# A change to a kernel

A Trainium2 kernel in raw Bass. Each change is traced through the code before it is run; then its result is given, and at the end why.

## The inputs

The reference program's inputs, by name, type and shape:

~~~text
x: float32 [8, 256, 128]
ctx_1024: float32 [8, 512, 128]
mask_1x1xSxS2_ff0: float32 [1, 1, 256, 512]
L0_xattn_Wq: float32 [128, 128]
L0_xattn_Wk: float32 [128, 128]
L0_xattn_Wv: float32 [128, 128]
L0_xattn_Wo: float32 [128, 128]
L0_ffn_gate_w: float32 [16, 128]
L0_ffn_bias_e: float32 [16]
L0_ffn_up_w: float32 [16, 64, 128]
L0_ffn_down_w: float32 [16, 128, 64]
L0_ffn_shared_up: float32 [256, 128]
L0_ffn_shared_down: float32 [128, 256]
L1_xattn_W: float32 [128, 256]
L1_xattn_b: float32 [128]
L1_ffn_w_router: float32 [128, 8]
L1_ffn_w_up: float32 [7, 128, 512]
L1_ffn_w_gate: float32 [7, 128, 512]
L1_ffn_w_down: float32 [7, 512, 128]
L1_ffn_ws_up: float32 [128, 512]
L1_ffn_ws_gate: float32 [128, 512]
L1_ffn_ws_down: float32 [512, 128]
L2_xattn_Wq: float32 [128, 128]
L2_xattn_bq: float32 [128]
L2_xattn_Aq: float32 [16, 128]
L2_xattn_Bq: float32 [128, 16]
L2_xattn_Wf: float32 [256, 128]
L2_xattn_bf: float32 [256]
L2_xattn_Af: float32 [16, 128]
L2_xattn_Bf: float32 [256, 16]
L2_xattn_Wp: float32 [128, 128]
L2_xattn_bp: float32 [128]
L2_xattn_Ap: float32 [16, 128]
L2_xattn_Bp: float32 [128, 16]
L2_ffn_gate: float32 [128, 8]
L2_ffn_experts_w1: float32 [8, 128, 512]
L2_ffn_experts_w2: float32 [8, 512, 128]
L2_ffn_experts_w3: float32 [8, 128, 512]
L3_xattn_Wq: float32 [128, 128]
L3_xattn_bq: float32 [128]
L3_xattn_Wk: float32 [128, 128]
L3_xattn_bk: float32 [128]
L3_xattn_Wv: float32 [128, 128]
L3_xattn_bv: float32 [128]
L3_xattn_Wo: float32 [128, 128]
L3_xattn_bo: float32 [128]
L3_ffn_expert_sel: float32 [64, 128]
L3_ffn_keys: float32 [64, 128, 128]
L3_ffn_values: float32 [64, 128, 128]
~~~

## The kernel

This version passes the check below. Parts that the changes do not touch are left out, as marked.

~~~python
from contextlib import ExitStack
import numpy as np
import concourse.bass as bass
from concourse import mybir
F32 = mybir.dt.float32
BF16 = mybir.dt.bfloat16
F16 = mybir.dt.float16
I32 = mybir.dt.int32
U32 = mybir.dt.uint32
ACT = mybir.ActivationFunctionType
ALU = mybir.AluOpType
AX = mybir.AxisListType
ds = bass.ds
P = 128
B = 8
# ... lines 16 to 24 left out
PARTS = 3
# ... lines 26 to 30 left out
E_GATED = 8
# ... lines 32 to 35 left out
REGION = N
TABLE3 = E3 * REGION + E3 * P
ZEROS = 2048
ZERO_PIECES = 17
ROUTED_SCALE = 2.5
L0_AT = E_GATED * GATED_COLS
ZERO_AT = L0_AT + 2 * 10 * P + 16
IOTA_AT, TRI_AT, PART_AT, BEFORE_AT, FIELD_AT, CONSTS = 0, 64, 192, 193, 209, 213
class Count:
    def __init__(self, eng, sem, base=0):
        self.eng, self.sem, self.base, self.n = eng, sem, base, 0
# ... lines 47 to 49 left out
    def wait(self):
        self.eng.wait_ge(self.sem, self.base + self.n)
# ... lines 52 to 54 left out
class Core:
    def __init__(self, nc, ctx):
# ... lines 57 to 70 left out
        self.rstd = self.sb("rstd", [P, NT], F32)
        self.shift = self.sb("shift", [P, NT], F32)
        self.ctx_sum = self.sb("ctx_sum", [P, B], F32)
        self.const = self.sb("const", [P, CONSTS], F32)
        self.w0_in, self.w1_in, self.w2_in, self.w3_in = (self.sem(f"w{n}_in") for n in range(4))
        self.rows_zero = self.sem("rows_zero")
        self.norm = {n: self.sem("norm_" + n) for n in ("stats", "var", "std", "by_dve", "by_act", "turned", "kept")}
        self.scattered, self.back_in = self.sem("scattered"), [self.sem(f"back_in{k}") for k in range(8)]
# ... lines 79 to 84 stand in the diff
        at = slice(tile, tile + 1) if isinstance(tile, int) else ds(tile, 1)
        return self.nc.vector.bn_stats(self.stats[:, at, :].rearrange("p o s -> p (o s)"), self.x[:, at, :].rearrange("p o d -> p (o d)"))
    def sb(self, name, shape, dt):
        return self.ctx.enter_context(self.nc.sbuf_tensor(name, shape, dt))
    def sem(self, name):
        return self.ctx.enter_context(self.nc.semaphore(name))
class Phase:
# ... lines 92 to 95 left out
    def sb(self, name, shape, dt):
        return self.buffers.enter_context(self.c.nc.sbuf_tensor(self.tag + name, shape, dt))
    def sem(self, name):
        s = self.signals.enter_context(self.c.nc.semaphore(self.tag + name))
        self.sems.append(s)
        return s
# ... lines 102 to 104 left out
def zero_used(c, sp):
    numbers = sorted(s.num for phase in c.used for s in phase.sems)
    while numbers:
        first = last = numbers.pop(0)
        while numbers and numbers[0] == last + 1:
            last = numbers.pop(0)
        sp.sem_clear(range(first, last + 1))
# ... lines 112 to 115 left out
def need(eng, sem, n):
    if not isinstance(n, int) or n > 0:
        eng.wait_ge(sem, n)
def norm_phase(c, n):
# ... lines 120 to 122 left out
    by = {0: ("by_dve", 3), 1: ("by_dve", 3), 2: ("by_dve", 3), 3: ("by_act", 1)}
    def tiles_of(name):
        return [t for t in range(NT) if by[t % 4][0] == name]
    with nc.Block() as block:
# ... lines 127 to 144 left out
        def _(act):
# ... lines 146 to 148 left out
            for t in tiles_of("by_act"):
                nc.scalar.activation(c.xn[:, t, :], c.x[:, TPB + t, :], ACT.Identity, bias=c.shift[:, t:t + 1],
# ... lines 151 to 163 left out
def background(c, layer, arg, sp, i):
    if layer == 0:
        cols, rows = L0_AT // 8, TABLE // 8
        sp.dma_start(c.wa[:, ds(cols * i, cols)], arg["f1_w"][:, ds(cols * i, cols)]).then_inc(c.w1_in, 16)
        zeros = c.wa[:, ZERO_AT:ZERO_AT + 1024].unsqueeze(1).to_broadcast([P, rows // 1024, 1024])
        sp.dma_start(c.rows_in[ds(rows * i, rows), :].rearrange("(p n r) d -> p n (r d)", p=P, r=8), zeros).then_inc(c.rows_zero, 16)
    else:
        if i < 2:
            cols = E_GATED * GATED_COLS // 8
            sp.wait_ge(c.rows3_zero, 16 * ZERO_PIECES)
            sp.dma_start(c.wb[:, cols * (6 + i):cols * (7 + i)], arg["f2_w"][:, cols * (6 + i):cols * (7 + i)]).then_inc(c.w2_in, 16)
        cols = 2 * P * E3 // 8
        sp.dma_start(c.wa[:, ds(cols * i, cols)], arg["f3_w"][:, ds(cols * i, cols)]).then_inc(c.w3_in, 16)
def attention_phase(c, layer, arg):
    nc = c.nc
    causal = layer == 2
    keys = 2 * P if causal else CTX
    kt_n = keys // P
    NA = NB = 1 if causal else 2
    SPAN = 384 if causal else 1024
    scale = float(D) ** -0.5
    tag = f"a{layer}_"
    with Phase(c, tag) as ph:
        sb, sem = ph.sb, ph.sem
# ... lines 188 to 204 left out
        k_dram = nc.dram_tensor(tag + "k_dram", [2, SLOTS, P, keys], BF16)
        q_dram = nc.dram_tensor(tag + "q_dram", [2, SLOTS, P, TOK], BF16)
# ... lines 207 to 210 left out
            E = sb("E", [P, EBUFS, SPAN], F32)
# ... lines 212 to 237 left out
        loaded, mask_in = sem("loaded"), sem("mask_in")
# ... lines 239 to 244 left out
        full_k, full_q, full_v = sem("full_k"), sem("full_q"), sem("full_v")
# ... lines 246 to 257 left out
        def reach(eng, s, n):
            if n > 0:
                eng.wait_ge(s, n)
# ... lines 261 to 265 left out
        def q_slots(b, first, n):
            return q_dram[b % 2, first:first + n].rearrange("s r k -> r s k"), q_part[:, 0:n, :]
# ... lines 268 to 275 left out
        with nc.Block() as block:
            @block.sync
            def _(sp):
                def load_ctx(b):
                    sp.dma_start(ctxT[:, b % 2, :], arg["ctxT"][:, b, 0:keys]).then_inc(ctx_in[b % 2], 16)
                def k_out(b):
                    reach(sp, parts_k, b + 1)
                    for first, n, part in ((0, 3, 0), (3, 2, 1), (5, 1, 2)):
                        sp.dma_start(k_dram[b % 2, first:first + n].rearrange("s r k -> r s k"),
                                     k_part[:, part:part + 1, :].to_broadcast([P, n, keys])).then_inc(out_k, 16)
                def q_out(b):
                    reach(sp, parts_q, b + 1)
                    for first, n in ((0, 3), (3, 2), (5, 1)):
                        sp.dma_start(*q_slots(b, first, n)).then_inc(out_q, 16)
                def parts_out(b, first=False):
                    for g in range(2):
                        reach(sp, stack[b % 2][g], 64 * (b // 2))
                    if first:
# ... lines 294 to 313 left out
                if causal:
                    load_ctx(0)
                    sp.dma_start(w[:, :, :], arg["a2_w"]).then_inc(loaded, 16)
                    sp.dma_start(lora_a[:, :, :], arg["a2_lora_a"]).then_inc(loaded, 16)
                    sp.dma_start(lora_b[:, :, :], arg["a2_lora_b"]).then_inc(loaded, 16)
                    sp.dma_start(bias_qk[:, :], arg["a2_bias_qk"]).then_inc(loaded, 16)
                    sp.dma_start(bias_row[:, :, :], arg["a2_bias_row"]).then_inc(loaded, 16)
                    sp.dma_start(bias_v[:, :], arg["a2_bias_v"]).then_inc(loaded, 16)
                    load_ctx(1)
                else:
                    xs = arg["x"].rearrange("b (t p) d -> p (b t) d", p=P)
                    sp.dma_start(c.x[:, TPB:TPB + 4, :], xs[:, 0:4, :]).then_inc(x_in[0], 16)
                    sp.dma_start(w[:, :, :], arg["a0_w"]).then_inc(loaded, 16)
# ... lines 327 to 338 left out
                parts_out(1, first=True)
# ... lines 340 to 346 left out
                for i in range(B):
# ... lines 348 to 360 left out
                    background(c, layer, arg, sp, i)
# ... lines 362 to 463 left out
            def _(dve):
# ... lines 465 to 472 left out
                def normalise_x(tiles, n):
                    first, last = tiles[0], tiles[-1] + 1
# ... lines 475 to 477 left out
                    rstd = c.rstd[:, first:last]
                    nc.vector.tensor_scalar(rstd, c.mean_var[:, first:last, 1], EPS, None, ALU.add).then_inc(var, 1)
                    dve.wait_ge(std, n + 1)
                    nc.vector.reciprocal(rstd, c.std[:, first:last]).then_inc(var, 1)
# ... lines 482 to 583 left out
            def _(act):
# ... lines 585 to 594 left out
                def keep_k(b):
# ... lines 596 to 598 left out
                    bias = bias_qk[:, 1:2] if causal else 0.0
                    nc.scalar.activation(k_part[:, 0, :], misc[:, 0:keys], ACT.Identity, bias=bias)
                    nc.scalar.activation(k_full[:, :], misc[:, 0:keys], ACT.Identity, bias=bias).then_inc(full_k, 1)
                def keep_q(b, bank=misc):
# ... lines 603 to 605 left out
                    bias = bias_q[:, :] if causal else 0.0
                    nc.scalar.activation(q_part[:, 0, :], bank[:, 0:TOK], ACT.Identity, bias=bias, scale=scale)
                    nc.scalar.activation(q_full[:, :], bank[:, 0:TOK], ACT.Identity, bias=bias, scale=scale).then_inc(full_q, 1)
                def keep_v(b, bank=misc):
                    reach(act, proj_v, b + 1)
                    reach(act, pv_done, GROUPS * (b - 1))
                    nc.scalar.copy(V[:, b % 2, :, :, 0:D], bank[:, 0:keys].rearrange("k (t h d) -> k t h d", t=kt_n, h=H)).then_inc(full_v, 1)
# ... lines 613 to 633 left out
                if causal:
                    act.wait_ge(loaded, LOADS)
                    nc.scalar.mul(bias_q[:, :], bias_qk[:, 0:1], scale).then_inc(bias_scaled, 1)
                    nc.scalar.activation(bias_vv[:, :], c.ident[:, :], ACT.Identity, bias=bias_v[:, :], scale=0.0).then_inc(bias_scaled, 1)
# ... lines 638 to 644 left out
                for first, n in ((0, 3), (3, 2), (5, 1)):
                    nc.scalar.dma_start(*q_slots(0, first, n)).then_inc(out_q, 16)
# ... lines 647 to 685 left out
            def _(pe):
# ... lines 687 to 736 left out
                def weigh_v(b, g, k):
                    G = GROUPS * b + g
                    n = H * b + 4 * g + 4
                    if k == 0:
                        reach(pe, cut_done if causal else exp_done, n if causal else NB * n)
                        reach(pe, full_v, b + 1)
                        reach(pe, norm_done, G - 1)
                    for m in range(4):
                        h = 4 * g + m
                        first = P * k if causal else 0
                        at = 2 * P * k if causal else TOK * k
                        last = nc.tensor.matmul(o_bank[G % 2][32 * m:32 * m + PVC, first:TOK], V[:, b % 2, k, h, :],
                                                E[:, h % EBUFS, at:at + TOK - first], start=(k == 0), stop=(k == kt_n - 1))
# ... lines 750 to 791 left out
                def program(masked):
# ... lines 793 to 810 left out
                    reach(pe, full_v, 1)
                    heads_together(masked, 0, 0, 0, H - LAG)
                    for i in range(B):
                        for h in range(1, H + 1):
# ... lines 815 to 840 left out
                            if h == 9 and i > 0:
                                reach(pe, full_v, min(i + 2, B))
# ... lines 843 to 846 left out
                            if h == LAG + 9 and i + 1 < B:
                                reach(pe, full_v, i + 2)
# ... lines 849 to 860 left out
                pe.wait_ge(loaded, LOADS)
# ... lines 862 to 892 left out
                        program(True)
                    with pe.Else():
                        program(False)
        release_used(c)
CHUNK = 512
NC = N // CHUNK
# ... lines 899 to 909 stand in the diff
    order = list(range(weighted, tiles)) + list(range(weighted))
    RB = 3 if gate else 12
    r = ph.sb("relu", [P, RB, CHUNK], F32)
    prod = ph.sb("prod", [P, 2, CHUNK], F32)
    hT = hidden[:, 0:2 * tiles * CHUNK].rearrange("p (b i t) -> p b i t", b=2, i=tiles)
    up_bank, side_bank, down_bank = c.bank[0:2], c.bank[2:4], c.bank[4:6]
    sides = tiles if gate else weighted
    up_done, side_done, act_done, prod_done, h_done = (ph.sem(n) for n in ("up_done", "side_done", "act_done", "prod_done", "h_done"))
    down_done, x_done = ph.sem("down_done"), ph.sem("x_done")
# ... lines 919 to 926 left out
    with nc.Block() as block:
        @block.sync
        def _(sp):
            router.loads(sp)
        @block.tensor
        def _(pe):
            def up_product(q, k):
                n, i = tiles * q + k, order[k]
                need(pe, act_done if not gate else prod_done, n - 1)
                rhs = c.xnT[:, CHUNK * (first + q):CHUNK * (first + q + 1)]
                nc.tensor.matmul(up_bank[n % 2][:, :], up[i], rhs, start=True, stop=True).then_inc(up_done, 1)
            def side_product(q, k):
# ... lines 939 to 941 left out
                rhs = c.xnT[:, CHUNK * (first + q):CHUNK * (first + q + 1)]
# ... lines 943 to 945 left out
                else:
                    lhsT, rows = router.scale_rows(i, q)
# ... lines 948 to 956 left out
            router.pe(pe)
            for q in range(chunks):
                if q == 0 and not gate:
                    for k in range(tiles):
                        up_product(q, k)
                    router.pe_weights(pe)
# ... lines 963 to 970 left out
        def _(act):
            router.act(act)
            for q in range(chunks):
                for k in range(tiles):
                    n = tiles * q + k
                    if gate:
                        act.wait_ge(side_done, n + 1)
                        need(act, h_done, n + 1 - RB)
                        nc.scalar.activation(r[:, n % RB, :], side_bank[n % 2][:, :], ACT.Silu).then_inc(act_done, 1)
                    else:
# ... lines 981 to 987 stand in the diff
        def _(dve):
            def add_to_x(q):
                dve.wait_ge(down_done, q + 1)
                xs = c.x[:, TPB + TPC * (first + q):TPB + TPC * (first + q + 1), :]
                nc.vector.tensor_tensor(xs, xs, down_bank[q % 2][:, :].rearrange("p (t d) -> p t d", t=TPC), ALU.add).then_inc(x_done, 1)
                if not gate:
                    dve.wait_ge(x_done, q + 1)
                    for t in range(TPC):
                        c.take_stats(TPB + TPC * (first + q) + t)
            router.dve(dve)
# ... lines 998 to 1015 left out
            router.dve_last(dve)
        @block.gpsimd
        def _(pool):
            router.pool(pool)
            if not gate:
                for q in range(chunks):
                    for k in range(tiles):
                        n, m = tiles * q + k, side_number(q, k)
                        need(pool, down_done, q - 1)
                        if m is None:
                            pool.wait_ge(act_done, n + 1)
                            first = r[:, n % RB, :]
                        else:
                            pool.wait_ge(prod_done, m + 1)
                            first = prod[:, m % 2, :]
                        nc.gpsimd.tensor_tensor(hT[:, q % 2, order[k], :], first, r[:, n % RB, :], ALU.mult).then_inc(h_done, 1)
class Router0:
    def __init__(self, c, ph, arg):
        self.c, self.arg = c, arg
        self.w = c.wa[:, L0_AT + 2 * HID0 * P:L0_AT + 2 * HID0 * P + E0]
        sb = ph.sb
        self.bias = sb("bias", [P, E0], F32)
# ... lines 1038 to 1050 left out
        self.weight = sb("weight", [P, NT, E0], F32)
        self.den = sb("den", [P, NT], F32)
        self.part = sb("part", [P, NT, PARTS, E0], BF16)
        self.partT = sb("partT", [PARTS * E0, N], BF16)
        self.loaded, self.logits, self.scored = ph.sem("r_loaded"), ph.sem("r_logits"), ph.sem("r_scored")
        self.step, self.ready = ph.sem("r_step"), ph.sem("r_ready")
        self.turned, self.kept, self.copied = ph.sem("r_turned"), ph.sem("r_kept"), ph.sem("r_copied")
# ... lines 1058 to 1063 stand in the diff
        for t in range(NT):
            last = nc.tensor.matmul(c.bank[7][:, E0 * t:E0 * t + E0], c.xnT[:, P * t:P * t + P], self.w, start=True, stop=True)
        last.then_inc(self.logits, 1)
    def pe_weights(self, pe):
        nc, c = self.c.nc, self.c
        pe.wait_ge(self.ready, 1)
        for t in range(NT):
            out = c.bank[6 + t // 8][:, :].bitcast(BF16)[0:PARTS * E0, P * (t % 8):P * (t % 8) + P]
            last = nc.tensor.transpose(out, self.part[:, t, :, :].rearrange("p m e -> p (m e)"), c.ident_bf[:, :])
            if t % 8 == 7:
                last.then_inc(self.turned, 1)
        pe.wait_ge(self.kept, 2)
        pe.wait_ge(self.copied, 1)
    def scale_rows(self, i, q):
        return self.spread[:, P * i:P * i + P], self.partT[:, CHUNK * q:CHUNK * q + CHUNK]
    def act(self, act):
# ... lines 1080 to 1090 stand in the diff
            act.wait_ge(self.turned, half + 1)
            nc.scalar.copy(self.partT[:, 1024 * half:1024 * half + 1024],
                           c.bank[6 + half][:, :].bitcast(BF16)[0:PARTS * E0, :]).then_inc(self.kept, 1)
    def dve_last(self, dve): pass
    def pool(self, pool):
        self.c.nc.gpsimd.memset(self.c.wb[:, 8 * 1536 - ZEROS:], 0.0).then_inc(self.c.zeros_set, 1)
        pool.wait_ge(self.loaded, 32)
        self.c.nc.gpsimd.tensor_copy(self.spread[:, :], self.spread_f[:, :]).then_inc(self.copied, 1)
    def dve(self, dve):
# ... lines 1100 to 1102 left out
        dve.wait_ge(self.loaded, 32)
        dve.wait_ge(self.scored, 1)
        step.link(v.tensor_tensor(self.sc[:, :, :], self.scores[:, :, :], self.bias[:, :].unsqueeze(1).to_broadcast([P, NT, E0]), ALU.add))
# ... lines 1106 to 1120 left out
        before = c.const[:, BEFORE_AT:BEFORE_AT + 16].rearrange("p (g h) -> p g h", g=4).unsqueeze(1).to_broadcast([P, NT, 4, 4])
# ... lines 1122 to 1146 left out
        part = [self.part[:, :, m, :] for m in range(PARTS)]
        step.link(v.tensor_copy(part[0], weight))
        step.link(v.tensor_tensor(weight, weight, part[0], ALU.subtract))
        step.link(v.tensor_copy(part[1], weight))
        v.tensor_tensor(part[2], weight, part[1], ALU.subtract).then_inc(self.ready, 1)
def layer0_ffn(c, arg):
    with Phase(c, "f0_") as ph:
        router = Router0(c, ph, arg)
        up = [c.wa[:, L0_AT + P * i:L0_AT + P * i + P] for i in range(HID0)]
        down = [c.wa[:, L0_AT + P * (HID0 + i):L0_AT + P * (HID0 + i) + P] for i in range(HID0)]
        dense_block(c, ph, up, None, down, 8, router, c.wb)
# ... lines 1158 to 1182 stand in the diff
                pe.wait_ge(rows_ready, 1)
                for t in range(NT):
                    out = c.bank[t // 4][:, P * (t % 4):P * (t % 4) + P]
                    nc.tensor.matmul(out, c.xnT[:, P * t:P * t + P], w[:, 0, :], start=True, stop=False)
                    nc.tensor.matmul(out, one_hot[:, t // TPB, :], rows[:, :], start=False, stop=True).then_inc(out_done, 1)
            @block.scalar
            def _(act):
# ... lines 1190 to 1196 stand in the diff
                    dve.wait_ge(out_done, 4 * (q + 1))
                    xs = c.x[:, TPB + 4 * q:TPB + 4 * q + 4, :]
                    nc.vector.tensor_tensor(xs, xs, c.bank[q][:, :].rearrange("p (t d) -> p t d", t=4), ALU.add).then_inc(added, 1)
                    dve.wait_ge(added, q + 1)
                    for t in range(4):
                        c.take_stats(TPB + 4 * q + t)
class Beside:
    def __init__(self, c, pool, dve_last):
        self.c, self.pool, self.dve_last = c, pool, dve_last
    def pe(self, pe):
# ... lines 1207 to 1213 stand in the diff
        at = (E_GATED - 1) * GATED_COLS
        gate, up, down = ([c.wa[:, at + skip + P * i:at + skip + P * i + P] for i in range(4)] for skip in (0, HID, 2 * HID))
        dense_block(c, ph, up, gate, down, 0, Beside(c, pool, dve_last), c.wa[:, L0_AT:], first, chunks)
class Routes3:
    def __init__(self, c, ph, arg):
        self.c, self.arg, self.E, self.K, self.last = c, arg, E3, 4, E3 - 1
        sb, sem = ph.sb, ph.sem
        E, K = self.E, self.K
        self.w = sb("w_router", [P, E], F32)
# ... lines 1223 to 1232 left out
        self.before = sb("before", [P, NT + 1, E], BF16)
# ... lines 1234 to 1253 left out
        self.loaded, self.step, self.const_bf = sem("r_loaded"), sem("r_step"), sem("r_const_bf")
        self.var, self.std, self.scaled = sem("r_var"), sem("r_std"), sem("r_scaled")
        self.turned, self.kept, self.logits, self.exped = sem("r_turned"), sem("r_kept"), sem("r_logits"), sem("r_exped")
        self.picked, self.ranked, self.placed, self.pos_done = sem("r_picked"), sem("r_ranked"), sem("r_placed"), sem("r_pos_done")
# ... lines 1258 to 1262 left out
    def load(self, sp):
        sp.dma_start(self.w[:, :], self.arg["e3_router"]).then_inc(self.loaded, 16)
# ... lines 1265 to 1302 left out
    def act_keep(self, act, b):
        act.wait_ge(self.turned, b + 1)
        need(act, self.logits, b - 1)
        self.c.nc.scalar.copy(self.xT[:, b % 2, :], self.turn_bank[:, 0:TOK]).then_inc(self.kept, 1)
    def pe_logits(self, pe, b):
        nc = self.c.nc
        pe.wait_ge(self.loaded, 16)
# ... lines 1310 to 1315 left out
    def act_exp(self, act, b):
        act.wait_ge(self.logits, b + 1)
        self.c.nc.scalar.activation(self.key[:, self.tiles(b), :], self.logit_bank[:, 0:TPB * self.E].rearrange("p (t e) -> p t e", t=TPB),
                                    ACT.Exp, scale=-1.0).then_inc(self.exped, 1)
    def dve_pick(self, dve, b):
        v, chain, at, E, K = self.c.nc.vector, self.chain, self.tiles(b), self.E, self.K
        key = self.key[:, at, :]
        dve.wait_ge(self.exped, b + 1)
        chain.link(v.tensor_scalar(key, key, -1.0, -1.0, ALU.mult, ALU.add))
        for t in range(TPB * b, TPB * b + TPB):
            chain.add(v.max(self.top[:, t, :], self.key[:, t, :]))
        chain.wait()
        for t in range(TPB * b, TPB * b + TPB):
            chain.add(v.max_index(self.at[:, t, :], self.top[:, t, :], self.key[:, t, :]))
        chain.wait()
        chain.link(v.tensor_copy(self.at_bf[:, at, :], self.at[:, at, 0:K]))
        need(dve, self.ranked, b - 1)
        hot, shape = self.hot[:, at, :, :], [P, TPB, K, E]
        with self.c.nc.allow_low_precision("counts up to 16 are exact"):
            chain.link(v.tensor_tensor(hot, self.iota_bf[:, :].unsqueeze(1).unsqueeze(1).to_broadcast(shape),
                                       self.at_bf[:, at, :].unsqueeze(3).to_broadcast(shape), ALU.is_equal))
            chain.link(v.tensor_tensor(self.pair[:, :, :, :], hot[:, :, 0:2, :], hot[:, :, 2:4, :], ALU.add))
            chosen = self.chosen[:, b % 2, :, :]
            chain.link(v.tensor_tensor(chosen, self.pair[:, :, 0, :], self.pair[:, :, 1, :], ALU.add))
            for t in range(TPB):
                n = TPB * b + t
                last = v.tensor_tensor(self.before[:, n + 1, :], self.before[:, n, :], chosen[:, t, :], ALU.add)
                if t < TPB - 1:
                    chain.link(last)
            last.then_inc(self.picked, 1)
            dve.wait_ge(self.picked, b + 1)
    def pe_rank(self, pe, b):
        nc, out = self.c.nc, self.rank_bank[:, 0:TPB * self.E]
        pe.wait_ge(self.const_bf, 2)
        pe.wait_ge(self.picked, b + 1)
        need(pe, self.placed, b)
        nc.tensor.matmul(out, self.tri[:, :], self.chosen[:, b % 2, :, :].rearrange("p t e -> p (t e)"), start=True, stop=False)
        nc.tensor.matmul(out, self.ones_bf[:, :], self.before[:, TPB * b:TPB * b + TPB, :].rearrange("p t e -> p (t e)"),
                         start=False, stop=True).then_inc(self.ranked, 1)
    def dve_place(self, dve, b):
        v, chain, K = self.c.nc.vector, self.chain, self.K
        dve.wait_ge(self.ranked, b + 1)
        ranks = self.rank_bank[:, 0:TPB * self.E].rearrange("p (t e) -> p t e", t=TPB)
        v.tensor_tensor(self.place[:, :, :], ranks, self.region[:, :].unsqueeze(1).to_broadcast([P, TPB, self.E]), ALU.add).then_inc(self.placed, 1)
        dve.wait_ge(self.placed, b + 1)
        chain.link(v.tensor_tensor(self.spread[:, :, :, :], self.hot[:, self.tiles(b), :, :],
                                   self.place[:, :, :].unsqueeze(2).to_broadcast([P, TPB, K, self.E]), ALU.mult))
        at = slice(TPB * K * b, TPB * K * (b + 1))
        chain.link(v.tensor_reduce(self.pos_f[:, at].rearrange("p (t k) -> p t k", t=TPB), self.spread[:, :, :, :], AX.X, ALU.add))
        v.tensor_copy(self.pos[:, at], self.pos_f[:, at]).then_inc(self.pos_done, 1)
    def pool_scatter(self, pool, b):
        c, K = self.c, self.K
        if b == 0:
            pool.wait_ge(c.rows3_zero, 16 * ZERO_PIECES)
        pool.wait_ge(self.pos_done, b + 1)
        for t in range(TPB * b, TPB * b + TPB):
            for j in range(K):
                pool.indirect_dma_start(out=c.rows3[:, :], out_offset=bass.IndirectOffsetOnAxis(ap=self.pos[:, K * t + j:K * t + j + 1], axis=0),
                                        in_=c.xn[:, t, :], in_offset=None).then_inc(c.scattered, 16)
    def pe_count(self, pe):
        pe.wait_ge(self.picked, NT // TPB)
        self.c.nc.tensor.matmul(self.count_bank[:, 0:self.E], self.ones_bf[:, :], self.before[:, NT, :], start=True, stop=True).then_inc(self.counted, 1)
    def dve_table(self, dve):
        nc, c, v, chain, E, cum = self.c.nc, self.c, self.c.nc.vector, self.chain, self.E, self.cum
# ... lines 1380 to 1390 left out
        part, table = c.const[:, PART_AT:PART_AT + 1], self.table_f
        chain.link(v.tensor_scalar(cum[:, 1 - now, :], cum[:, now, :], part, None, ALU.is_le))
# ... lines 1393 to 1396 left out
        chain.link(v.tensor_tensor(table[:, 2:3], part, table[:, 2:3], ALU.subtract))
# ... lines 1398 to 1414 left out
        v, chain, K, E = self.c.nc.vector, Count(dve, self.packing), self.K, self.E
# ... lines 1416 to 1424 left out
def layer3_attention(c, arg, routes):
    nc = c.nc
    KT = CTX // P
    with Phase(c, "a3_") as ph:
        sb, sem = ph.sb, ph.sem
# ... lines 1430 to 1443 left out
        loaded, biased = sem("loaded"), sem("biased")
        ctx_in = [sem(f"ctx_in{p}") for p in range(2)]
        proj_q, proj_k, proj_v = sem("proj_q"), sem("proj_k"), sem("proj_v")
        full_q, full_k, full_v = sem("full_q"), sem("full_k"), sem("full_v")
# ... lines 1448 to 1453 left out
        with nc.Block() as block:
            @block.sync
            def _(sp):
                sp.dma_start(w[:, :, :], arg["a3_w"]).then_inc(loaded, 16)
                sp.dma_start(bias_qk[:, :], arg["a3_bias_qk"]).then_inc(loaded, 16)
                sp.dma_start(bias_vo[:, :, :], arg["a3_bias_vo"]).then_inc(loaded, 16)
# ... lines 1460 to 1467 left out
            def _(pe):
                def project(b):
                    p = b % 2
                    pe.wait_ge(ctx_in[p], 16 * (b // 2) + 16)
                    need(pe, full_k, b)
                    need(pe, routes.exped, b - 2)
                    nc.tensor.matmul(k_bank[:, :], w[:, 1, :], ctxT[:, p, :], start=True, stop=True).then_inc(proj_k, 1)
                    need(pe, full_q, b)
# ... lines 1476 to 1482 stand in the diff
                def find_logits(b):
                    pe.wait_ge(full_q, b + 1)
                    pe.wait_ge(full_k, b + 1)
                    for t in range(TPB):
                        need(pe, exp_done, 2 * b + t - 1)
                        nc.tensor.matmul(l_bank[t][:, :], qT[:, b % 2, P * t:P * t + P], kT[:, b % 2, :], start=True, stop=True).then_inc(logits, 1)
# ... lines 1489 to 1495 left out
                def weigh(b):
                    pe.wait_ge(kept, 2 * b + 2)
                    pe.wait_ge(full_v, b + 1)
                    need(pe, x_done, b)
                    for k in range(KT):
                        last = nc.tensor.matmul(o_bank[:, 0:TOK], v[:, b % 2, k, :], probT[:, k, :], start=(k == 0), stop=(k == KT - 1))
                    last.then_inc(head_out, 1)
                def project_out(b):
                    pe.wait_ge(head_kept, b + 1)
                    for t in range(TPB):
                        last = nc.tensor.matmul(o_bank[:, TOK + P * t:TOK + P * t + P], headT[:, P * t:P * t + P], w[:, 3, :],
                                                start=True, stop=True)
                    last.then_inc(out_done, 1)
                pe.wait_ge(loaded, 48)
                project(0)
                find_logits(0)
                for b in range(B):
# ... lines 1513 to 1532 stand in the diff
            @block.scalar
            def _(act):
                def project(b):
                    act.wait_ge(proj_k, b + 1)
                    need(act, logits, 2 * b - 2)
                    nc.scalar.activation(kT[:, b % 2, :], k_bank[:, :], ACT.Identity, bias=bias_qk[:, 1:2]).then_inc(full_k, 1)
                    act.wait_ge(proj_q, b + 1)
                    nc.scalar.activation(qT[:, b % 2, :], q_bank[:, 0:TOK], ACT.Identity, bias=bias_q[:, :], scale=scale).then_inc(full_q, 1)
                def exps(b):
                    for t in range(TPB):
# ... lines 1543 to 1545 left out
                        nc.scalar.activation(prob[:, b % 2, t, :], l_bank[t][:, :], ACT.Exp, bias=neg_max[:, b % 2, t:t + 1],
                                             accum_out=total[:, b % 2, t:t + 1]).then_inc(exp_done, 1)
                act.wait_ge(loaded, 48)
                nc.scalar.mul(bias_q[:, :], bias_qk[:, 0:1], scale).then_inc(biased, 1)
                act.wait_ge(biased, 1)
                project(0)
                exps(0)
                for b in range(B):
                    if b >= 1:
# ... lines 1555 to 1569 stand in the diff
            @block.vector
            def _(dve):
                def keep_v(b):
                    dve.wait_ge(proj_v, b + 1)
                    need(dve, head_out, b - 1)
                    nc.vector.tensor_tensor(v[:, b % 2, :, :], v_bank[:, :].rearrange("p (t d) -> p t d", t=KT),
                                            bias_vo[:, 0:1, :].to_broadcast([P, KT, P]), ALU.add).then_inc(full_v, 1)
# ... lines 1577 to 1590 left out
                dve.wait_ge(loaded, 48)
# ... lines 1592 to 1594 left out
                for b in range(B):
                    for t in range(TPB):
                        dve.wait_ge(turned, 2 * b + t + 1)
                        need(dve, head_out, b)
                        nc.vector.tensor_copy(probT[:, :, P * t:P * t + P], p_bank[t][:, :].rearrange("p (k q) -> p k q", k=KT)).then_inc(kept, 1)
                    nc.vector.reciprocal(inverse[:, b % 2, :], total[:, b % 2, :]).then_inc(inv_done, 1)
                    if b >= 1:
# ... lines 1602 to 1616 stand in the diff
            @block.gpsimd
            def _(pool):
                pool.wait_ge(loaded, 48)
                xs = c.x[:, TPB:, :]
                nc.gpsimd.tensor_tensor(xs, xs, bias_vo[:, 1:2, :].to_broadcast([P, NT, P]), ALU.add).then_inc(bias_added, 1)
                for b in range(B):
                    routes.pool_scatter(pool, b)
def layer3(c, arg):
    with Phase(c, "r3_") as ph:
        routes = Routes3(c, ph, arg)
        layer3_attention(c, arg, routes)
        experts_phase(c, 3, arg, routes)
class Experts:
    def __init__(self, layer):
        self.layer = layer
        self.gated = layer != 3
        self.E = E3 if layer == 3 else E_GATED
        self.K = {1: 1, 2: 2, 3: 4}[layer]
        self.last = self.E - 2 if layer == 1 else self.E - 1
        self.before = {1: 0, 2: NT, 3: 3 * NT}[layer]
# ... lines 1637 to 1641 left out
def in_slots(nc, eng, T, slot, first=2):
    for k in range(first + 4):
        slot(0, k)
    with eng.Fori(4, T - 4, 4) as s:
        s = nc.s_assert_within(s, 4, T - 8, skip_runtime_bounds_check_because="the loop goes by fours")
        for k in range(first, first + 4):
            slot(s, k)
    for k in range(first, 6):
        slot(T - 4, k)
def experts_phase(c, layer, arg, routes=None):
    nc = c.nc
    m = Experts(layer)
    E, K, T, W = m.E, m.K, m.steps, m.per_step * P
    PER_SLOT = 16 if routes is None else 32
    weights, weights_in = (c.wb, c.w2_in) if layer == 2 else (c.wa, c.w1_in if layer == 1 else c.w3_in)
# ... lines 1657 to 1663 stand in the diff
            at_f = sb("at_f", [P, NT, K], F32)
            gate = sb("gate", [P, NT, K], F32)
            small = sb("small", [P, 2, NT], F32)
            at_bf = sb("at_bf", [P, NT, K], BF16)
            iota_bf = sb("iota_bf", [P, E], BF16)
            hot = sb("hot", [P, NT, K, E], BF16)
            chosen = sb("chosen", [P, NT, E], BF16)
# ... lines 1671 to 1691 left out
        BACK = 16 if layer == 1 else 8
        back = sb("back", [P, BACK, P], F32)
        rows_out = nc.dram_tensor(f"rows_out{layer}", [m.tiles * P, P], F32)
        loaded, logits_done, key_done, step_done = sem("loaded"), sem("logits_done"), sem("key_done"), sem("step_done")
# ... lines 1696 to 1710 left out
        def rows_at(eng, s, k, j):
            n = 4 * s + (4 * k + j)
            at = eng.value_load(routes.first_row[0:1, ds(n, 1)] if not isinstance(n, int) else routes.first_row[0:1, n:n + 1],
                                min_val=0, max_val=TABLE3 - P)
            return c.rows3[ds(at, P), :]
# ... lines 1716 to 1724 left out
        def gather(pool):
            for k in range(4):
                pool.wait_ge(stored[k], 16 * T // 4)
            for n in range(NT * K):
                need(pool, back_used, n - BACK + 1)
                pool.indirect_dma_start(out=back[:, n % BACK, :], out_offset=None, in_=rows_out[:, :],
                                        in_offset=bass.IndirectOffsetOnAxis(ap=pos[:, n:n + 1], axis=0)).then_inc(c.back_in[n % 8], 16)
        def combine(dve):
            for n in range(NT * K):
# ... lines 1734 to 1739 left out
                if n % K == 0 and n and layer != 3:
                    dve.wait_ge(back_used, n)
                    c.take_stats(TPB + n // K - 1)
            if layer != 3:
                dve.wait_ge(back_used, NT * K)
                c.take_stats(TPB + NT - 1)
        def route():
# ... lines 1747 to 1753 stand in the diff
                def _(pool):
                    if layer != 1:
# ... lines 1756 to 1762 stand in the diff
                    last.then_inc(logits_done, 1)
                    pe.wait_ge(const_bf, 2)
                    pe.wait_ge(sums_done, 1)
                    half = max(1, NT * E // 512)
                    per = NT // half
                    for b in range(half):
                        out = c.bank[2 + b][:, 0:per * E]
                        nc.tensor.matmul(out, tri[:, :], chosen[:, per * b:per * b + per, :].rearrange("p t e -> p (t e)"), start=True, stop=False)
                        nc.tensor.matmul(out, ones_bf[:, :], sums[:, 0, per * b:per * b + per, :].rearrange("p t e -> p (t e)"), start=False, stop=True)
# ... lines 1772 to 1779 stand in the diff
                        nc.scalar.activation(key[:, :, :], key[:, :, :], ACT.Exp).then_inc(key_done, 1)
                    if layer == 2:
                        act.wait_ge(gate_go, 1)
                        nc.scalar.activation(gate[:, :, 1], small[:, 0, :], ACT.Exp).then_inc(key_done, 1)
                @block.vector
                def _(dve):
# ... lines 1786 to 1792 left out
                    if layer == 1:
# ... lines 1794 to 1806 left out
                    if layer == 2:
# ... lines 1808 to 1816 left out
                    if layer == 1:
# ... lines 1818 to 1852 left out
                    part = NT // 4
                    for g in range(4):
                        tiles = slice(part * g, part * g + part)
                        ranks = c.bank[2 + part * g // per][:, part * g % per * E:(part * g % per + part) * E]
                        step.link(v.tensor_tensor(place[:, tiles, :], ranks.rearrange("p (t e) -> p t e", t=part),
                                                  cum[:, 2:3, :].to_broadcast([P, part, E]), ALU.add))
                        step.link(v.tensor_tensor(spread[:, tiles, :, :], hot[:, tiles, :, :],
                                                  place[:, tiles, :].unsqueeze(2).to_broadcast([P, part, K, E]), ALU.mult))
                        at_pos = slice(part * K * g, part * K * (g + 1))
                        step.link(v.tensor_reduce(pos_f[:, at_pos].rearrange("p (t k) -> p t k", t=part), spread[:, tiles, :, :], AX.X, ALU.add))
# ... lines 1863 to 1867 left out
        if layer == 1:
            layer1_shared(c, "s1_", 0, NC // 2, scatter, lambda dve: None)
        with nc.Block() as block:
            @block.sync
            def _(sp):
# ... lines 1873 to 1879 left out
                def store(s, k):
                    sp.wait_ge(y_ready, s + k + 1)
                    sp.dma_start(rows_of(rows_out, s + k), columns(y, k)).then_inc(stored[k % 4], 16)
# ... lines 1883 to 1890 left out
                in_slots(nc, sp, T, slot, first=1)
            @block.gpsimd
            def _(pool):
# ... lines 1894 to 1900 left out
                if routes is not None:
# ... lines 1902 to 1904 left out
                    in_slots(nc, pool, T, slot, first=1)
                    pool.wait_ge(routes.packing, 16)
                if layer != 1:
# ... lines 1908 to 2034 left out
            def _(dve):
# ... lines 2036 to 2060 left out
                if layer != 1:
                    combine(dve)
        if layer == 1:
# ... lines 2064 to 2082 left out
def build(nc, arg, out, phases=ALL_PHASES):
# ... lines 2084 to 2096 left out
def laid_out(inputs):
# ... lines 2098 to 2120 left out
    o["e1_router"], o["e2_router"], o["e3_router"] = a["L1_ffn_w_router"], a["L2_ffn_gate"], a["L3_ffn_expert_sel"].T
    o["a1_w"] = np.stack([a["L1_xattn_W"][:, :P].T, a["L1_xattn_W"][:, P:].T])
    o["a1_bias"] = a["L1_xattn_b"][None]
    o["one_hot8"] = np.repeat(np.eye(B, dtype=np.float32)[:, :, None], P, axis=2)
# ... lines 2125 to 2130 left out
def kernel(**inputs):
# ... lines 2132 to 2135 left out
    arg = {k: nc.dram_tensor("in_" + k, v.shape, mybir.dt.from_np(v.dtype), kind="ExternalInput").ap() for k, v in arrays.items()}
    out = nc.dram_tensor("out", (B, TOK, P), F32, kind="ExternalOutput").ap()
# ... lines 2138 to 2140 left out
~~~

## The check

Each version is built for the chip and then run in the instruction-level simulator with its race detector on. The run must end, and the outputs must be finite and agree with the reference within bounds. A version can fail by a data race, a semaphore race, a deadlock, NaN or inf, wrong values, a read of memory that it has not written, or a refusal by the build. The simulator fills memory that was never written with NaN and refuses most reads of bytes that still belong to an earlier tile.

## Change 1, to the kernel above

~~~diff
--- before.py
+++ after.py
@@ -79,6 +79,9 @@
         self.rows_in = nc.dram_tensor("rows_in", [TABLE, P], F32)
         self.rows3, self.rows3_zero = nc.dram_tensor("rows3", [TABLE3, P], F32), self.sem("rows3_zero")
         self.zeros_set = self.sem("zeros_set")
+        self.a1_w, self.a1_bias = self.sb("a1_w", [P, 2, P], F32), self.sb("a1_bias", [1, P], F32)
+        self.a1_one_hot, self.e1_router = self.sb("a1_one_hot", [B, B, P], F32), self.sb("e1_router", [P, E_GATED], F32)
+        self.a1_in, self.e1_in = self.sem("a1_in"), self.sem("e1_in")
         self.wiping = False
         self.bank = [ctx.enter_context(nc.psum_tensor(f"bank{i}", [P, 512], F32)) for i in range(8)]
     def take_stats(self, tile):
@@ -899,11 +902,12 @@
 TPC = CHUNK // P
 E0 = 16
 HID0 = 8 + 2
-def zero_pieces(c, act, first, last):
+def zero_pieces(c, sp, first, last):
     part = TABLE3 // ZERO_PIECES
     zeros = c.wb[:, E_GATED * GATED_COLS - ZEROS:].unsqueeze(1).to_broadcast([P, part // ZEROS, ZEROS])
     for n in range(first, last):
-        act.dma_start(c.rows3[part * n:part * n + part, :].rearrange("(p n r) d -> p n (r d)", p=P, r=ZEROS // P), zeros).then_inc(c.rows3_zero, 16)
+        need(sp, c.rows3_zero, 16 * (n - 3))
+        sp.dma_start(c.rows3[part * n:part * n + part, :].rearrange("(p n r) d -> p n (r d)", p=P, r=ZEROS // P), zeros).then_inc(c.rows3_zero, 16)
 def dense_block(c, ph, up, gate, down, weighted, router, hidden, first=0, chunks=NC):
     nc = c.nc
     tiles = len(up)
@@ -981,7 +985,6 @@
                         act.wait_ge(up_done, n + 1)
                         need(act, h_done, n + 1 - RB)
                         nc.scalar.activation(r[:, n % RB, :], up_bank[n % 2][:, :], ACT.Relu).then_inc(act_done, 1)
-                    router.act_beside(act, n)
                 if q == 0 and not gate:
                     router.act_weights(act)
         @block.vector
@@ -1058,6 +1061,13 @@
     def loads(self, sp):
         sp.dma_start(self.bias[:, :], self.arg["f0_bias"]).then_inc(self.loaded, 16)
         sp.dma_start(self.spread_f[:, :], self.arg["spread0"]).then_inc(self.loaded, 16)
+        c = self.c
+        sp.dma_start(c.a1_w[:, :, :], self.arg["a1_w"].rearrange("n p d -> p n d")).then_inc(c.a1_in, 16)
+        sp.dma_start(c.a1_bias[:, :], self.arg["a1_bias"]).then_inc(c.a1_in, 16)
+        sp.dma_start(c.a1_one_hot[:, :, :], self.arg["one_hot8"]).then_inc(c.a1_in, 16)
+        sp.dma_start(c.e1_router[:, :], self.arg["e1_router"]).then_inc(c.e1_in, 16)
+        sp.wait_ge(c.zeros_set, 1)
+        zero_pieces(c, sp, 0, 12)
     def pe(self, pe):
         nc, c = self.c.nc, self.c
         pe.wait_ge(c.w0_in, 16)
@@ -1080,11 +1090,6 @@
         nc, c = self.c.nc, self.c
         act.wait_ge(self.logits, 1)
         nc.scalar.activation(self.scores[:, :, :], c.bank[7][:, 0:NT * E0].rearrange("p (t e) -> p t e", t=NT), ACT.Sigmoid).then_inc(self.scored, 1)
-    def act_beside(self, act, n):
-        if n == 0:
-            act.wait_ge(self.c.zeros_set, 1)
-        if n % 3 == 0:
-            zero_pieces(self.c, act, n // 3, n // 3 + 1)
     def act_weights(self, act):
         nc, c = self.c.nc, self.c
         for half in range(2):
@@ -1158,25 +1163,21 @@
 def layer1_attention(c, arg):
     nc = c.nc
     with Phase(c, "a1_") as ph:
-        w = ph.sb("w", [P, 2, P], F32)
-        bias = ph.sb("bias", [1, P], F32)
-        one_hot = ph.sb("one_hot", [B, B, P], F32)
+        w, bias, one_hot = c.a1_w, c.a1_bias, c.a1_one_hot
         mean = ph.sb("mean", [P, B], F32)
         rows = ph.sb("rows", [B, P], F32)
-        loaded, mean_ready, rows_out, rows_ready = (ph.sem(n) for n in ("loaded", "mean", "rows_out", "rows_ready"))
+        mean_ready, rows_out, rows_ready = (ph.sem(n) for n in ("mean", "rows_out", "rows_ready"))
         out_done, added = ph.sem("out_done"), ph.sem("added")
         with nc.Block() as block:
             @block.sync
             def _(sp):
-                sp.dma_start(w[:, :, :], arg["a1_w"].rearrange("n p d -> p n d")).then_inc(loaded, 16)
-                sp.dma_start(bias[:, :], arg["a1_bias"]).then_inc(loaded, 16)
-                sp.dma_start(one_hot[:, :, :], arg["one_hot8"]).then_inc(loaded, 16)
+                zero_pieces(c, sp, 12, 15)
                 cols = E_GATED * GATED_COLS // 8
                 for n in range(6):
                     sp.dma_start(c.wb[:, cols * n:cols * n + cols], arg["f2_w"][:, cols * n:cols * n + cols]).then_inc(c.w2_in, 16)
             @block.tensor
             def _(pe):
-                pe.wait_ge(loaded, 48)
+                pe.wait_ge(c.a1_in, 48)
                 pe.wait_ge(mean_ready, 1)
                 nc.tensor.matmul(c.bank[7][0:B, 0:P], mean[:, :], w[:, 1, :], start=True, stop=False)
                 nc.tensor.matmul(c.bank[7][0:B, 0:P], c.ones[0:1, 0:B], bias[:, :], start=False, stop=True).then_inc(rows_out, 1)
@@ -1190,7 +1191,6 @@
                 nc.scalar.mul(mean[:, :], c.ctx_sum[:, :], 1.0 / CTX).then_inc(mean_ready, 1)
                 act.wait_ge(rows_out, 1)
                 nc.scalar.copy(rows[:, :], c.bank[7][0:B, 0:P]).then_inc(rows_ready, 1)
-                zero_pieces(c, act, 14, 16)
             @block.vector
             def _(dve):
                 for q in range(NT // 4):
@@ -1207,7 +1207,6 @@
         pe.wait_ge(self.c.w1_in, 16 * 8)
     def loads(self, sp): pass
     def act(self, act): pass
-    def act_beside(self, act, n): pass
     def dve(self, dve): pass
 def layer1_shared(c, tag, first, chunks, pool, dve_last):
     with Phase(c, tag) as ph:
@@ -1476,7 +1475,7 @@
                     need(pe, routes.kept, b - 2)
                     nc.tensor.matmul(q_bank[:, 0:TOK], w[:, 0, :], c.xnT[:, TOK * b:TOK * b + TOK], start=True, stop=True).then_inc(proj_q, 1)
                     need(pe, full_v, b)
-                    need(pe, routes.placed, b - 2)
+                    need(pe, routes.placed, b - 3)
                     for t in range(KT):
                         last = nc.tensor.matmul(v_bank[:, P * t:P * t + P], ctxT[:, p, P * t:P * t + P], w[:, 2, :], start=True, stop=True)
                     last.then_inc(proj_v, 1)
@@ -1513,20 +1512,21 @@
                     turn(b)
                     if b < B - 1:
                         project(b + 1)
+                    weigh(b)
                     if b >= 1:
                         pe.wait_ge(full_q, min(b + 2, B))
                         routes.pe_turn(pe, b - 1)
-                    weigh(b)
+                    if b < B - 1:
+                        find_logits(b + 1)
+                    if b >= 2:
+                        pe.wait_ge(full_v, min(b + 2, B))
+                        routes.pe_rank(pe, b - 2)
+                    project_out(b)
                     if b >= 1:
                         pe.wait_ge(full_k, min(b + 2, B))
                         routes.pe_logits(pe, b - 1)
-                    if b < B - 1:
-                        find_logits(b + 1)
-                    project_out(b)
-                    if b >= 1:
-                        pe.wait_ge(full_v, min(b + 2, B))
-                        routes.pe_rank(pe, b - 1)
                 routes.pe_turn(pe, B - 1)
+                routes.pe_rank(pe, B - 2)
                 routes.pe_logits(pe, B - 1)
                 routes.pe_rank(pe, B - 1)
                 routes.pe_count(pe)
@@ -1555,15 +1555,15 @@
                         routes.act_std(act, b - 1)
                     if b < B - 1:
                         project(b + 1)
-                    if b >= 1:
-                        routes.act_keep(act, b - 1)
                     act.wait_ge(head_out, b + 1)
                     need(act, out_done, b)
                     nc.scalar.copy(headT[:, :], o_bank[:, 0:TOK]).then_inc(head_kept, 1)
                     if b >= 1:
-                        routes.act_exp(act, b - 1)
+                        routes.act_keep(act, b - 1)
                     if b < B - 1:
                         exps(b + 1)
+                    if b >= 1:
+                        routes.act_exp(act, b - 1)
                 routes.act_std(act, B - 1)
                 routes.act_keep(act, B - 1)
                 routes.act_exp(act, B - 1)
@@ -1602,15 +1602,17 @@
                         routes.dve_scale(dve, b - 1)
                     if b < B - 1:
                         keep_v(b + 1)
+                    if b >= 2:
+                        routes.dve_pick(dve, b - 2)
                     if b < B - 1:
                         maxima(b + 1)
-                    if b >= 1:
-                        routes.dve_pick(dve, b - 1)
+                    if b >= 2:
+                        routes.dve_place(dve, b - 2)
                     add_to_x(b)
                     routes.dve_variance(dve, b)
-                    if b >= 1:
-                        routes.dve_place(dve, b - 1)
                 routes.dve_scale(dve, B - 1)
+                routes.dve_pick(dve, B - 2)
+                routes.dve_place(dve, B - 2)
                 routes.dve_pick(dve, B - 1)
                 routes.dve_place(dve, B - 1)
                 routes.dve_table(dve)
@@ -1657,7 +1659,7 @@
     with Phase(c, f"e{layer}_") as ph:
         sb, sem = ph.sb, ph.sem
         if routes is None:
-            w_router = sb("w_router", [P, E], F32)
+            w_router = sb("w_router", [P, E], F32) if layer != 1 else c.e1_router
             key = sb("key", [P, NT, E], F32)
             top = sb("top", [P, NT, 8], F32)
             at = sb("at", [P, NT, 8], U32)
@@ -1747,7 +1749,10 @@
             with nc.Block() as block:
                 @block.sync
                 def _(sp):
-                    sp.dma_start(w_router[:, :], arg[f"e{layer}_router"]).then_inc(loaded, 16)
+                    if layer == 1:
+                        zero_pieces(c, sp, 15, ZERO_PIECES)
+                    else:
+                        sp.dma_start(w_router[:, :], arg[f"e{layer}_router"]).then_inc(loaded, 16)
                     sp.wait_ge(owner_done, 1)
                     sp.dma_start(owner_row[:, :], owner_f[:, 1:2]).then_inc(owner_in, 16)
                 @block.gpsimd
@@ -1756,7 +1761,7 @@
                         scatter(pool)
                 @block.tensor
                 def _(pe):
-                    pe.wait_ge(loaded, 16)
+                    pe.wait_ge(c.e1_in if layer == 1 else loaded, 16)
                     for t in range(NT):
                         out = c.bank[t * E // 512][:, E * t % 512:E * t % 512 + E]
                         last = nc.tensor.matmul(out, c.xnT[:, P * t:P * t + P], w_router[:, :], start=True, stop=True)
@@ -1772,8 +1777,6 @@
                     nc.tensor.matmul(c.bank[4][:, 0:E], ones_bf[:, :], sums[:, 0, NT, :], start=True, stop=True).then_inc(counted, 1)
                 @block.scalar
                 def _(act):
-                    if layer == 1:
-                        zero_pieces(c, act, 16, ZERO_PIECES)
                     act.wait_ge(logits_done, 1)
                     if layer == 1:
                         act.wait_ge(step_done, 4)
~~~

### Trace

1. Hunks in order.
 - Core: adds SBUF `a1_w`, `a1_bias`, `a1_one_hot`, `e1_router` and semaphores `a1_in`, `e1_in`.
 - `zero_pieces`: issues from sync, adds `need(sp, c.rows3_zero, 16 * (n - 3))`.
 - `dense_block`: drops `act_beside`.
 - `Router0.loads`: four more loads, a `zeros_set` wait, pieces 0 to 11. `Router0.act_beside` goes.
 - `layer1_attention`: uses the Core buffers, pieces 12 to 14 on sync, PE waits `a1_in` 48. The ACT pieces go.
 - `Beside`: `act_beside` goes.
 - Layer 3 attention: `placed` need becomes b - 3. PE, ACT and DVE orders change, with rank/pick/place one batch later.
 - Experts: layer 1 takes `c.e1_router`, sync issues pieces 15 and 16, PE waits `e1_in`. The ACT piece goes.

2. New operands. `a1_w` takes 1024 bytes per partition, `a1_bias` 512, `a1_one_hot` 8*128*4 = 4096, `e1_router` 32: 5664 bytes, held for the whole kernel. The complete allocation is in left-out lines, so no total can be formed. Each is written by a DMA under its own name in layer 0. PE waits `a1_in` for 48 = 3*16, the full count, and `e1_in` for 16, its only increment. These waits close the reads.

3. Piece coverage. Before: n = 0, 3, ..., 39 gives 14 pieces, then 14 to 15, then 16. Now 0..11, 12..14, 15..16: again 17. `background` waits `16 * ZERO_PIECES` = 272, which is reachable.

4. Zero source. `wb` from 12288 - 2048 = 10240 is set by the pool memset. Sync waits `zeros_set` 1 before the first piece. Layer 0's `hT` takes columns 0 to 2*10*512 = 10240, ending exactly below. The six `f2_w` pieces end at 9216. Pieces 6 and 7 of `f2_w` cover 9216 to 12288 and are issued only after `rows3_zero` reaches 272. No overlap is left.

5. The new throttle wait, by hand. n = 0..3 give -48, -32, -16, 0: `need` skips them all. Four DMAs are then on the sync queue, all incrementing `rows3_zero` by 16. At n = 4 sync waits for 16. Which increments can satisfy it? Piece 0's engines may give 10 and piece 1's 6. At n = 5 the wait is 32 with five issued; at n = 11 it is 128 with eleven issued.

6. Does issue on one queue order them? The Trainium skill's DMA page says completion is not FIFO per issuing engine, and that two in-flight DMAs sharing one semaphore can meet a partial threshold with a mixture of increments; it asks for one semaphore per in-flight slot. Nothing between pieces 0 and 3 waits. So the wait for 16 can be met by different increments. The data consequence is nil, since the pieces write disjoint rows from constant zeros, but the wait itself is ambiguous. The kernel elsewhere splits such semaphores: `back_in[n % 8]`, `stored[k % 4]`, `ctx_in[b % 2]`, and its printed waits on shared DMA counts ask for totals (32, 48, 272). This new wait is different in kind.

7. Does it recur? In layer 1 attention n = 12 waits 144 with twelve issued; n = 14 waits 176 with fourteen. In the expert route n = 15 waits 192 with fifteen issued and n = 16 waits 208. A barrier at block end is not shown to drain DMAs.

8. Layer 3, does `placed` b - 3 suffice? Trip b projects b + 1 and needs `placed` b - 2. The last rank before it is rank(b - 3) in trip b - 1, whose place makes `placed` b - 2. At b = 3: project(4) needs 1, and rank(0) ran in trip 2. The need protects the bank exactly. `pe_rank` still follows a wait on `full_v` min(b + 2, B), so keep_v(b + 1) has read it.

9. Cycle check at b = 4. PE: weigh(4), turn(3), find_logits(5), rank(2), project_out(4), logits(3). DVE: scale(3), keep_v(5), pick(2), maxima(5), place(2), add_to_x(4). pick(2) needs `exped` 3, from ACT at the end of trip 3, which needs logits(2) from PE trip 3. maxima(5) needs find_logits(5), issued before rank(2). ACT: project(5), head copy after weigh(4), keep(3) after turn(3), exps(5) after maxima(5), exp(3) after logits(3). project_out needs `head_kept` only. No cycle appears.

10. Bank reuse. logits(b - 1) follows project(b + 1), whose `exped` need is b - 1, so exp(b - 2) is done. In trip 7 there is no project, but rank(5) waits `picked` 6, which follows exp(5). In the tail, rank(6) waits `picked` 7 before logits(7), covering exp(6). rank(6) needs `placed` 6, from place(5) in trip 7. turn(7) follows logits(6), whose `kept` wait presumably stands in left-out lines; that order is the old one.

11. Buffers by parity. pick(b) needs `ranked` b - 1, guarding `chosen[b % 2]` against rank(b - 2). keep(b) needs `logits` b - 1, guarding `xT`. weigh(b) needs `x_done` b, set by add_to_x(b - 1). Each holds in the new order.

12. Weighing. The layer 3 reordering traces clean and the new loads are covered. The remaining fault is the throttle on `rows3_zero`, met first at n = 4 in layer 0: up to four DMAs share one semaphore and an intermediate threshold is waited on. A race detector that treats DMA completions as unordered should report it as a semaphore race. The doubt is whether the detector takes DMAs of one queue as ordered, in which case the version likely passes. The unformed SBUF total is a smaller doubt.

Verdict before the run: it fails with a semaphore race (chance of passing: 30 in 100).

### Result

The version failed with a semaphore race.

~~~text
SemaphoreRace: SP (I-9386) waits for semaphore $121 rows3_zero >= 16, which can be met by SP (I-9381) (incremented it to 16) and also by SP (I-9384) (incremented it to 64): on hardware the wait may pass after either.
~~~

## Trying a fix

Steps 5 and 6 found it. `rows3_zero >= 16` is the wait before piece 4; I-9381 and I-9384, with totals 16 and 64, fit pieces 0 and 3. A repair must wait only for everything issued: `16 * n` before every fourth piece. It covers all three callers and keeps the cap of four.

~~~diff
--- before.py
+++ after.py
@@ -907,5 +907,6 @@
     zeros = c.wb[:, E_GATED * GATED_COLS - ZEROS:].unsqueeze(1).to_broadcast([P, part // ZEROS, ZEROS])
     for n in range(first, last):
-        need(sp, c.rows3_zero, 16 * (n - 3))
+        if n % 4 == 0:
+            need(sp, c.rows3_zero, 16 * n)
         sp.dma_start(c.rows3[part * n:part * n + part, :].rearrange("(p n r) d -> p n (r d)", p=P, r=ZEROS // P), zeros).then_inc(c.rows3_zero, 16)
 def dense_block(c, ph, up, gate, down, weighted, router, hidden, first=0, chunks=NC):
~~~

The waits are now 64, 128, 192 and 256 before pieces 4, 8, 12 and 16, each the exact total issued, so no subset can meet them; later increments are ordered after the wait on sync. At most four pieces stay in flight and the final 272 is unchanged. No space or semaphore is added. The remaining risk is a second fault in the reordered layer 3 or in left-out lines, which the first race may have hidden. Chance of passing: 84 in 100.

The patched version passed the check.

The run confirms that the race at `rows3_zero` is gone and that it hid no second fault; the patched version was not run on a chip. The patch cures the fault: each emitted wait now asks for all pieces issued. It gives up the sliding window: pieces 4, 8, 12 and 16 each wait for all earlier pieces, where the change let three of them remain unfinished. The try said that a repair must wait for everything issued, and that is too strict. Four semaphores, with piece n counted on number n % 4 and waiting there for `16 * (n // 4)`, would keep the window, provided that the final waits asked for the full count of all four; that form was not run. No other printed place needs mending.

## Why change 1 failed

The rule that decides the case is in the Trainium skill's DMA page: completion is not FIFO per issuing engine, and DMAs in flight on one semaphore blur an intermediate count. The kernel before change 1 had the shared semaphore too, but its printed waits asked for `16 * ZERO_PIECES`, the total.

Only the checker objects: by the code the pieces write disjoint rows from constant zeros, and `rows3` and the zero source are reused after the full 272. An early pass would only loosen the throttle (not run on a chip).

The trace in hindsight. The verdict before the run was right, and steps 5 and 6 decided it. Step 2 could not form the SBUF total and step 10 rested on a left-out `kept` wait ("presumably"). The message answers step 12's doubt for this wait: the detector does not take the increments of these two DMAs on `rows3_zero` as ordered, though both are on one queue. The patched version keeps the new buffers and the layer 3 order, so the space fits and that reordering passed the check. The recurrences in step 7 were not reported separately. In the patched version the waits for 144, 176 and 208 are gone, and 192 is asked before piece 12, where it is the total issued.

To carry over. When a throttle wait is added to a stream of DMAs sharing one semaphore, check each increment that a threshold does not count: it must be ordered after the wait, or after the increments that the wait counts. Otherwise a later DMA can help to meet the threshold, even from the same queue. Waiting for everything issued so far satisfies this, and so does one semaphore for each slot in flight.
